# A change to a kernel

A Trainium2 kernel in raw Bass. Each change is traced through the code before it is run; then its result is given, and at the end why.

## The inputs

From the reference program:

~~~python
kernel_name = 'mk_adj_preln_d2_adj_r2_2d683a'
_drawn_inputs = setup_inputs
def setup_inputs(seed: int=0):
    np.random.seed(seed)
    _w = jnp.asarray
    def _rec_inputs():
        import jax
        import jax.numpy as jnp
        _gk = jax.random.key(seed)
        x = -0.000929 + 1 * jax.random.normal(jax.random.fold_in(_gk, 1), (4096, 128), jnp.float32)
        _a = jax.random.bernoulli(jax.random.fold_in(_gk, 2), 0.00390625, (4096, 4096))
        adj = _a.astype(jnp.int32)
        return (x, adj)
    x, adj = _rec_inputs()
    def _L0_gnn_setup():
        import jax
        import jax.numpy as jnp
        import numpy as np
        from jax import lax
        N = 4096
        F = 128
        CHUNK = 64
        key = jax.random.key(seed)
        kx, ka = jax.random.split(key)
        X = jax.random.normal(kx, (N, F), dtype=jnp.float32)
        adj = jax.random.randint(ka, (N, N), 0, 2, dtype=jnp.int32)
        return {'X': X, 'adj': adj}
    _L0_gnn_all = _L0_gnn_setup()
    _L0_gnn_in = {k: v for k, v in _L0_gnn_all.items() if k in ()}
    del _L0_gnn_all
    def _L1_gnn_setup():
        import jax, jax.numpy as jnp
        import numpy as np
        NEG_INF = -9000000000000000.0
        ALPHA = 0.2
        key = jax.random.key(seed)
        k1, k2, k3, k4 = jax.random.split(key, 4)
        N, F_IN, H, D = (4096, 128, 4, 32)
        h = jax.random.normal(k1, (N, F_IN), dtype=jnp.float32)
        adj = jax.random.randint(k2, (N, N), 0, 2, dtype=jnp.int32)
        W = jax.random.normal(k3, (F_IN, H * D), dtype=jnp.float32) * (1.0 / np.sqrt(F_IN))
        a = jax.random.normal(k4, (1, H, 2 * D), dtype=jnp.float32)
        return {'h': h, 'adj': adj, 'W': W, 'a': a}
    _L1_gnn_all = _L1_gnn_setup()
    _L1_gnn_in = {k: v for k, v in _L1_gnn_all.items() if k in ('W', 'a')}
    del _L1_gnn_all
    return {'x': x, 'adj': adj, 'L1_gnn_W': _L1_gnn_in['W'], 'L1_gnn_a': _L1_gnn_in['a']}
def setup_inputs(seed=0):
    import zlib
    import numpy as np
    out = dict(_drawn_inputs(seed))
    spreads = {}
    factors = {}
    for name, (base, spread) in spreads.items():
        noise = np.random.default_rng([zlib.crc32(name.encode()), seed]).standard_normal(out[name].shape)
        drawn = base * np.exp(spread * noise) if base else spread * noise
        out[name] = jnp.asarray(drawn.astype(out[name].dtype))
    for name, factor in factors.items():
        out[name] = (out[name] * factor).astype(out[name].dtype)
    return out
~~~

## The kernel

This version passes the check below. Parts that the changes do not touch are left out, as marked.

~~~python
import numpy as np
import concourse.bass as bass
from concourse import mybir
from contextlib import ExitStack
F32 = mybir.dt.float32
BF16 = mybir.dt.bfloat16
I32 = mybir.dt.int32
ALU = mybir.AluOpType
ACT = mybir.ActivationFunctionType
AX = mybir.AxisListType
P = 128
ROUNDS = 4
# ... lines 13 to 18 stand in the diff
def emit(nc, x_dram, adj_dram, w_dram, a_dram, out_dram):
    N, F = x_dram.shape
    H, D2 = a_dram.shape[1], a_dram.shape[2]
    D = D2 // 2
    NC = N // P
    GW = 512
    NG = N // GW
    GB = GW // P
    E = F + 2 * H
# ... lines 28 to 33 stand in the diff
        return ctx.enter_context(nc.semaphore(name))
    with ctx:
        def sb(name, shape, dt, where=ctx):
            return where.enter_context(nc.sbuf_tensor(name, shape, dt))
        banks = [ctx.enter_context(nc.psum_tensor(f"bank{i}", [P, 512], F32)) for i in range(8)]
        ident = sb("ident", [P, P], F32)
        xs = sb("xs", [P, NC, F], F32)
        w_ext = sb("w_ext", [P, E], F32)
        acc = sb("acc", [P, N], F32)
        stats = sb("stats", [P, NC, 6], F32)
# ... lines 44 to 46 left out
        def layernorm_relu(vec, link, h, sqrt_in_ready, sqrt_done, count):
            for b in range(NC):
                last = nc.vector.bn_stats(stats[:, b, :], xs[:, b, :])
            link(last)
            for b in range(NC):
                last = nc.vector.bn_aggr(mv[:, b, :], stats[:, b, :])
            link(last)
            nc.vector.tensor_scalar(rstd[:], mv[:, :, 1], EPS, None, ALU.add).then_inc(sqrt_in_ready, 1)
            link(nc.vector.tensor_tensor(h[:], xs[:], mv[:, :, 0:1].to_broadcast([P, NC, F]), ALU.subtract))
            vec.wait_ge(sqrt_done, count)
# ... lines 57 to 59 left out
        def linker(vec, s):
            count = [0]
            def link(ins):
                count[0] += 1
                ins.then_inc(s, 1)
                vec.wait_ge(s, count[0])
            return link
        first = ExitStack()
        with first:
# ... lines 69 to 74 left out
            with scope:
# ... lines 76 to 83 left out
                with nc.Block() as block:
                    @block.sync
                    def _(sp):
                        sp.dma_start(xs[:], x_view).then_inc(x_in, 16)
                        sp.dma_start(w_ext[:, 0:F], w_dram).then_inc(w_in, 16)
                        for s in range(2):
                            sp.dma_start(adjs[s][:], adj_chunks[s]).then_inc(adj_in[s], 16)
                        sp.wait_ge(a_zero, 1)
                        for k in range(2):
                            for hd in range(H):
                                sp.dma_start(a_diag[hd * D:(hd + 1) * D, k * H + hd:k * H + hd + 1],
                                             a_dram[0, hd, k * D:(k + 1) * D].unsqueeze(1)).then_inc(a_in, 16)
# ... lines 96 to 111 left out
                    def _(act):
                        act.wait_ge(wt_ps, 1)
                        nc.scalar.copy(wt[:], banks[0][:, 0:P]).then_inc(wt_sb, 1)
                        act.wait_ge(wa_ps, 1)
                        nc.scalar.copy(w_ext[:, F:E], banks[1][:, 0:2 * H]).then_inc(wa_sb, 1)
                        act.wait_ge(var_ready, 1)
                        nc.scalar.activation(rstd[:], rstd[:], ACT.Sqrt).then_inc(sqrt_done, 1)
                        act.wait_ge(wa_sb, 1)
                    @block.tensor
                    def _(pe):
                        pe.wait_ge(ident_built, 1)
                        pe.wait_ge(w_in, 16)
                        nc.tensor.transpose(banks[0][:, 0:P], w_ext[:, 0:F], ident[:]).then_inc(wt_ps, 1)
                        pe.wait_ge(wt_sb, 1)
                        pe.wait_ge(a_in, 16 * 2 * H)
                        nc.tensor.matmul(banks[1][:, 0:2 * H], wt[:], a_diag[:], start=True, stop=True).then_inc(wa_ps, 1)
                    @block.vector
                    def _(vec):
                        link = linker(vec, vec0)
                        link(nc.vector.memset(acc[:], 0.0))
                        vec.wait_ge(x_in, 16)
                        layernorm_relu(vec, link, h, var_ready, sqrt_done, 1)
                        for k in range(2):
                            link(nc.vector.tensor_copy(hparts[:, :, k, :], h[:]))
                            if k == 0:
                                link(nc.vector.tensor_tensor(h[:], h[:], hparts[:, :, k, :], ALU.subtract))
                        link(nc.vector.tensor_tensor(hparts[:, :, 2, :], h[:], hparts[:, :, 1, :], ALU.subtract))
            scope = ExitStack()
            with scope:
                adj16 = [sb(f"adj16_{i}", [P, GW], BF16, scope) for i in range(2)]
                mask_t = [sb(f"mask_t{i}", [P, N], BF16, scope) for i in range(2)]
                code = [sb(f"code{i}", [P, N], BF16, scope) for i in range(2)]
                hcur = [sb(f"hcur{i}", [P, 3, F], BF16, scope) for i in range(2)]
                pick = [[sb(f"pick{i}_{r}", [P, GW], BF16, scope) for r in range(ROUNDS)] for i in range(2)]
                opick = [sb(f"opick{g}", [P, GW], BF16, scope) for g in range(NG)]
                last_row = [sb(f"last_row{i}", [P, N // P], BF16, scope) for i in range(2)]
                rowmax = sb("rowmax", [P, 1], F32, scope)
                allmax = sb("allmax", [P, 1], F32, scope)
                top = [sb(f"top{i}", [1, 1], I32, scope) for i in range(2)]
                want = sb("want", [P, 1], F32, scope)
                adj16_ready = sem("adj16_ready")
                turned = sem("turned")
                mask_ready = sem("mask_ready")
                coded = sem("coded")
                code_ready = sem("code_ready")
# ... lines 157 to 162 stand in the diff
                last_in = [sem(f"last_in{i}") for i in range(2)]
                rowmax_ready, allmax_ready, top_ready = sem("rowmax_ready"), sem("allmax_ready"), sem("top_ready")
                o_pick, o_gathered, o_maxed, want_set = sem("o_pick"), sem("o_gathered"), sem("o_maxed"), sem("want_set")
                turn_ps = [banks[i][:, 0:GW // 2].bitcast(BF16) for i in range(2)]
                code_ps = [banks[2 + i] for i in range(2)]
                gath_ps = [banks[4 + r] for r in range(ROUNDS)]
                chunk = lambda t, s: 2 * t + s
                with nc.Block() as block:
                    @block.sync
                    def _(sp):
                        def serve(c, s, t, load):
# ... lines 174 to 179 stand in the diff
                        with sp.Fori(0, NC // 2 - 1) as t:
                            for s in range(2):
# ... lines 182 to 187 stand in the diff
                            u = NG * c + g
                            b = g % 2
                            if g == 0:
                                act.wait_ge(adj_in[s], 16 * (t + 1))
                            if reuse or g >= 2:
# ... lines 193 to 198 stand in the diff
                                act.wait_ge(chunk_done, c - 1)
                            nc.scalar.copy(code[s][:, g * GW:(g + 1) * GW], code_ps[b][:]).then_inc(code_ready, 1)
                            if g == 0:
                                nc.scalar.copy(hcur[s][:], hparts[:, bass.ts(c, 1), :, :] if not isinstance(c, int)
                                               else hparts[:, c:c + 1, :, :]).then_inc(hcur_ready, 1)
# ... lines 204 to 206 left out
                        with act.Fori(1, NC // 2) as t:
# ... lines 208 to 211 left out
                    def _(pe):
                        n_over = pe.alloc_register("pe_over")
                        pe.reg_mov(n_over, 0)
                        def front(c, s, g, reuse):
# ... lines 216 to 218 left out
                            if reuse or g >= 2:
                                pe.wait_ge(mask_ready, u - 1)
                            for k in range(GB):
                                last = nc.tensor.transpose(turn_ps[b][:, k * P:(k + 1) * P],
                                                           adj16[b][:, k * P:(k + 1) * P], ident16[:])
                            last.then_inc(turned, 1)
                            pe.wait_ge(mask_ready, u + 1)
                            if reuse or g >= 2:
                                pe.wait_ge(code_ready, u - 1)
# ... lines 228 to 241 left out
                        def more_rounds(c, s):
                            hold(pe, top_ready, c + 1, pe_passed)
                            high = pe.value_load(top[s][0:1, 0:1], min_val=0, max_val=2 * P)
                            with pe.If(high >= 2 * ROUNDS + 1):
                                hold(pe, maxed, ROUNDS * NG * (c + 1), pe_passed)
                                with pe.Fori(2 * ROUNDS + 1, high + 1, 2):
                                    before = pe.snap(n_over)
                                    for g in range(NG):
# ... lines 250 to 252 left out
                                        for k in range(3):
                                            last = nc.tensor.matmul(gath_ps[g % 4][:], hcur[s][:, k, :], opick[g][:],
                                                                    start=(k == 0), stop=(k == 2))
                                        last.then_inc(o_gathered, 1)
                                    pe.wait_ge(o_maxed, before + NG)
                                    pe.reg_add(n_over, n_over, NG)
                        def body(c, s, reuse, more):
                            for g in range(NG):
                                if more:
                                    front(c + 1, 1 - s, g, True)
                                gather(c, s, g, reuse)
                            more_rounds(c, s)
                        for g in range(NG):
                            front(0, 0, g, False)
                        body(0, 0, False, True)
                        body(1, 1, True, True)
                        with pe.Fori(1, NC // 2 - 1) as t:
                            for s in range(2):
                                body(chunk(t, s), s, True, True)
                        body(NC - 2, 0, True, True)
# ... lines 273 to 304 stand in the diff
                                nc.vector.tensor_reduce(rowmax[:], last_row[s][:], AX.X, ALU.max).then_inc(rowmax_ready, 1)
                            if g == 7:
# ... lines 307 to 316 stand in the diff
                            with vec.If(high >= 2 * ROUNDS + 1):
                                vec.reg_add(n_want, n_want, 1)
                                nc.vector.memset(want[:], float(2 * ROUNDS + 1)).then_inc(want_set, 1)
                                with vec.Fori(2 * ROUNDS + 1, high + 1, 2):
                                    before = vec.snap(n_over)
                                    turn = vec.snap(n_want)
                                    vec.wait_ge(want_set, turn)
                                    for g in range(NG):
                                        nc.vector.tensor_scalar(opick[g][:], code[s][:, g * GW:(g + 1) * GW],
                                                                want[:, 0:1], None, ALU.is_equal).then_inc(o_pick, 1)
                                    for g in range(NG):
                                        vec.wait_ge(o_gathered, before + g + 1)
                                        view = acc[:, g * GW:(g + 1) * GW]
                                        nc.vector.tensor_tensor(view, gath_ps[g % 4][:], view, ALU.max).then_inc(o_maxed, 1)
                                    vec.wait_ge(o_maxed, before + NG)
                                    vec.reg_add(n_over, n_over, NG)
                                    nc.vector.tensor_scalar(want[:], want[:], 2.0, None, ALU.add).then_inc(want_set, 1)
# ... lines 334 to 347 stand in the diff
            h2t = acc
            scope = ExitStack()
            with scope:
                h2 = sb("h2", [P, NC, F], F32, scope)
                x1_ps, x1_done, h2_ready, h2t_ps, h2t_done = (sem("x1_ps"), sem("x1_done"), sem("h2_ready"),
                                                              sem("h2t_ps"), sem("h2t_done"))
                vec2, var2_ready, sqrt2_done, wh_ps, wh_done = (sem("vec2"), sem("var2_ready"), sem("sqrt2_done"),
                                                                sem("wh_ps"), sem("wh_done"))
                NW = NC // 2
                with nc.Block() as block:
                    @block.tensor
                    def _(pe):
                        for g in range(NG):
                            if g >= 4:
                                pe.wait_ge(x1_done, g - 3)
                            for k in range(GB):
                                b = GB * g + k
                                last = nc.tensor.transpose(banks[g % 4][:, k * P:(k + 1) * P], acc[:, b * P:(b + 1) * P],
                                                           ident[:])
                            last.then_inc(x1_ps, 1)
                        pe.wait_ge(h2_ready, 1)
                        for g in range(NG):
# ... lines 370 to 374 left out
                            last.then_inc(h2t_ps, 1)
                        for w in range(NW):
                            pe.wait_ge(h2t_done, (2 * w) // GB + 1)
                            if w >= 4:
                                pe.wait_ge(wh_done, w - 3)
                            for k in range(2):
                                c = 2 * w + k
                                last = nc.tensor.matmul(banks[w % 4][:, k * E:(k + 1) * E], h2t[:, c * P:(c + 1) * P],
                                                        w_ext[:], start=True, stop=True)
                            last.then_inc(wh_ps, 1)
                    @block.vector
                    def _(vec):
                        link = linker(vec, vec2)
                        for g in range(NG):
                            vec.wait_ge(x1_ps, g + 1)
                            view = xs[:, GB * g:GB * (g + 1), :]
                            nc.vector.tensor_tensor(view, banks[g % 4][:].rearrange("p (b f) -> p b f", f=F), view,
                                                    ALU.add).then_inc(x1_done, 1)
                        vec.wait_ge(x1_done, NG)
                        layernorm_relu(vec, link, h2, var2_ready, sqrt2_done, 1)
                        vec.sem_inc(h2_ready, 1)
                    @block.scalar
                    def _(act):
                        act.wait_ge(var2_ready, 1)
                        nc.scalar.activation(rstd[:], rstd[:], ACT.Sqrt).then_inc(sqrt2_done, 1)
                        for g in range(NG):
                            act.wait_ge(h2t_ps, g + 1)
                            nc.scalar.copy(h2t[:, g * GW:(g + 1) * GW], banks[4 + g % 4][:]).then_inc(h2t_done, 1)
                        for w in range(NW):
                            act.wait_ge(wh_ps, w + 1)
# ... lines 405 to 411 stand in the diff
    adj_rows, out_rows = v["adj_rows"], v["out_rows"]
    scope = ExitStack()
    with scope:
        wrep = sb("wrep", [P, H, P], F32, scope)
        drow = sb("drow", [P, H, N], F32, scope)
        arow = sb("arow", [P, N], I32, scope)
        keep = sb("keep", [P, N], F32, scope)
        fill = sb("fill", [P, N], F32, scope)
        e = sb("e", [P, N], F32, scope)
# ... lines 421 to 426 left out
        neg = sb("neg", [P, F], F32, scope)
        wrep_ready, drow_ps, drow_done = sem("wrep_ready"), sem("drow_ps"), sem("drow_done")
        arow_in, arow_free, e_ready, p_ready, p_ps, p_evac, pv, vec3, s_elu, elu_exp, o_ready, stored = (
            sem(n) for n in ("arow_in", "arow_free", "e_ready", "p_ready", "p_ps", "p_evac", "pv", "vec3", "s_elu",
                             "elu_exp", "o_ready", "stored"))
        VL = 3 + 6 * H + 3
        with nc.Block() as block:
            @block.sync
            def _(sp):
                with sp.Fori(0, NC) as b:
                    sp.wait_ge(arow_free, b + 1)
                    sp.dma_start(arow[:], adj_rows[b]).then_inc(arow_in, 16)
                    sp.wait_ge(o_ready, b + 1)
                    sp.dma_start(out_rows[b], o[:]).then_inc(stored, 16)
                sp.wait_ge(stored, 16 * NC)
# ... lines 442 to 494 left out
                    def link(ins):
                        count[0] += 1
                        ins.then_inc(vec3, 1)
                        vec.wait_ge(vec3, VL * b + count[0])
# ... lines 499 to 542 left out
~~~

## The check

Each version is built for the chip and then run in the instruction-level simulator with its race detector on. The run must end, and the outputs must be finite and agree with the reference within bounds. A version can fail by a data race, a semaphore race, a deadlock, NaN or inf, wrong values, a read of memory that it has not written, or a refusal by the build. The simulator fills memory that was never written with NaN and refuses most reads of bytes that still belong to an earlier tile.

## Change 1, to the kernel above

~~~diff
--- before.py
+++ after.py
@@ -13,6 +13,8 @@
 EPS = 1e-5
 ALPHA = 0.2
 NEG_INF = 9000000000000000.0
+SPREAD = 60.0
+LARGEST = 1e6
 def hold(engine, semaphore, value, passed):
     engine.wait_ge(semaphore, value)
     engine.sem_inc(passed, 1)
@@ -28,6 +30,8 @@
     adj_chunks = adj_dram.rearrange("(b p) (c j) -> c p b j", p=P, j=P)
     adj_rows = adj_dram.rearrange("(b p) j -> b p j", p=P)
     x_view = x_dram.rearrange("(b p) f -> p b f", p=P)
+    mask_dram = nc.dram_tensor("mask_t_dram", (N, N), BF16, kind="Internal").ap()
+    mask_rows = mask_dram.rearrange("(c p) i -> c p i", p=P)
     out_rows = out_dram.rearrange("(b p) f -> b p f", p=P)
     ctx = ExitStack()
     def sem(name):
@@ -157,6 +161,7 @@
                 hcur_ready = sem("hcur_ready")
                 pick_ready = sem("pick_ready")
                 gathered = sem("gathered")
+                mask_out = [sem(f"mask_out{i}") for i in range(2)]
                 pool_passed, pe_passed, vec_passed = sem("pool_passed"), sem("pe_passed"), sem("vec_passed")
                 maxed = sem("maxed")
                 chunk_done = sem("chunk_done")
@@ -174,6 +179,8 @@
                             if load:
                                 sp.wait_ge(adj16_ready, NG * (c + 1))
                                 sp.dma_start(adjs[s][:], adj_chunks[c + 2]).then_inc(adj_in[s], 16)
+                            sp.wait_ge(mask_ready, NG * (c + 1))
+                            sp.dma_start(mask_rows[c], mask_t[s][:]).then_inc(mask_out[s], 16)
                             sp.wait_ge(code_ready, NG * (c + 1))
                             sp.dma_start(last_row[s][:], code[s][P - 1:P, :]
                                          ).then_inc(last_in[s], 16)
@@ -182,6 +189,8 @@
                                 serve(chunk(t, s), s, t, True)
                         for s in range(2):
                             serve(NC - 2 + s, s, NC // 2 - 1, False)
+                        for s in range(2):
+                            sp.wait_ge(mask_out[s], 16 * (NC // 2))
                     @block.scalar
                     def _(act):
                         def front(c, s, t, g, reuse):
@@ -193,6 +202,8 @@
                                 act.wait_ge(turned, u - 1)
                             nc.scalar.copy(adj16[b][:], adjs[s][:, GB * g:GB * (g + 1), :]).then_inc(adj16_ready, 1)
                             act.wait_ge(turned, u + 1)
+                            if reuse and g == 0:
+                                act.wait_ge(mask_out[s], 16 * t)
                             nc.scalar.copy(mask_t[s][:, g * GW:(g + 1) * GW], turn_ps[b]).then_inc(mask_ready, 1)
                             act.wait_ge(coded, u + 1)
                             if reuse and g == 0:
@@ -273,32 +284,22 @@
                         body(NC - 1, 1, True, False)
                     @block.gpsimd
                     def _(pool):
-                        def picks(c, s, g, reuse):
-                            u = NG * c + g
-                            if reuse or g >= 2:
-                                pool.wait_ge(gathered, ROUNDS * (u - 1))
-                            hold(pool, code_ready, u + 1, pool_passed)
-                            for r in range(ROUNDS):
-                                nc.gpsimd.tensor_scalar(pick[g % 2][r][:], code[s][:, g * GW:(g + 1) * GW],
-                                                        float(2 * r + 1), None, ALU.is_equal).then_inc(pick_ready, 1)
-                            if g == 5:
-                                hold(pool, rowmax_ready, c + 1, pool_passed)
-                                nc.gpsimd.partition_all_reduce(allmax[:], rowmax[:], P, bass.bass_isa.ReduceOp.max
-                                                               ).then_inc(allmax_ready, 1)
-                        for s in range(2):
-                            for g in range(NG):
-                                picks(s, s, g, s == 1)
-                        with pool.Fori(1, NC // 2) as t:
-                            for s in range(2):
-                                for g in range(NG):
-                                    picks(chunk(t, s), s, g, True)
+                        with pool.Fori(0, NC) as c:
+                            hold(pool, rowmax_ready, c + 1, pool_passed)
+                            nc.gpsimd.partition_all_reduce(allmax[:], rowmax[:], P, bass.bass_isa.ReduceOp.max
+                                                           ).then_inc(allmax_ready, 1)
                     @block.vector
                     def _(vec):
                         n_over = vec.alloc_register("vec_over")
                         vec.reg_mov(n_over, 0)
                         n_want = vec.alloc_register("vec_want")
                         vec.reg_mov(n_want, 0)
-                        def maxima(c, s, t, g):
+                        def pick_one(c, s, g, r):
+                            if r == 0:
+                                vec.wait_ge(code_ready, NG * c + g + 1)
+                            nc.vector.tensor_scalar(pick[g % 2][r][:], code[s][:, g * GW:(g + 1) * GW],
+                                                    float(2 * r + 1), None, ALU.is_equal).then_inc(pick_ready, 1)
+                        def maxima(c, s, t, g, nxt):
                             u = NG * c + g
                             if g == 2:
                                 vec.wait_ge(last_in[s], 16 * (t + 1))
@@ -307,10 +308,11 @@
                                 vec.wait_ge(allmax_ready, c + 1)
                                 nc.vector.tensor_copy(top[s][:], allmax[0:1, :]).then_inc(top_ready, 1)
                             for r in range(ROUNDS):
+                                if nxt is not None:
+                                    pick_one(*nxt, r)
                                 vec.wait_ge(gathered, ROUNDS * u + r + 1)
                                 view = acc[:, g * GW:(g + 1) * GW]
                                 nc.vector.tensor_tensor(view, gath_ps[r][:], view, ALU.max).then_inc(maxed, 1)
-                                vec.wait_ge(maxed, ROUNDS * u + r + 1)
                         def more_rounds(c, s):
                             hold(vec, top_ready, c + 1, vec_passed)
                             high = vec.value_load(top[s][0:1, 0:1], min_val=0, max_val=2 * P)
@@ -334,14 +336,19 @@
                                     vec.reg_add(n_want, n_want, 1)
                                 turn = vec.snap(n_want)
                                 hold(vec, want_set, turn, vec_passed)
-                        def body(c, s, t):
+                        def body(c, s, t, more=True):
                             for g in range(NG):
-                                maxima(c, s, t, g)
+                                nxt = (c, s, g + 1) if g < NG - 1 else (c + 1, 1 - s, 0) if more else None
+                                maxima(c, s, t, g, nxt)
                             more_rounds(c, s)
                             vec.sem_inc(chunk_done, 1)
-                        with vec.Fori(0, NC // 2) as t:
+                        for r in range(ROUNDS):
+                            pick_one(0, 0, 0, r)
+                        with vec.Fori(0, NC // 2 - 1) as t:
                             for s in range(2):
                                 body(chunk(t, s), s, t)
+                        body(NC - 2, 0, NC // 2 - 1)
+                        body(NC - 1, 1, NC // 2 - 1, False)
         second = ExitStack()
         with second:
             wh = sb("wh", [P, NC, E], F32, second)
@@ -405,7 +412,376 @@
                             nc.scalar.copy(wh[:, 2 * w:2 * w + 2, :],
                                            banks[w % 4][:, 0:2 * E].rearrange("p (k e) -> p k e", e=E)).then_inc(wh_done, 1)
                         act.wait_ge(wh_done, NW)
-            general_attention(nc, sem, sb, banks, locals())
+            gmax = sb("gmax", [P, 2 * H], F32, second)
+            flag = sb("flag", [P, 1], I32, second)
+            scope = ExitStack()
+            with scope:
+                lmax = sb("lmax", [P, 2 * H], F32, scope)
+                test = sb("test", [P, 3], F32, scope)
+                spread = sb("spread", [P, H], F32, scope)
+                vec4, lmax_ready, gmax_ready = sem("vec4"), sem("lmax_ready"), sem("gmax_ready")
+                with nc.Block() as block:
+                    @block.gpsimd
+                    def _(pool):
+                        pool.wait_ge(lmax_ready, 1)
+                        nc.gpsimd.partition_all_reduce(gmax[:], lmax[:], P, bass.bass_isa.ReduceOp.max).then_inc(gmax_ready, 1)
+                    @block.vector
+                    def _(vec):
+                        link = linker(vec, vec4)
+                        dst = wh[:, :, F + H:E].rearrange("p c h -> p h c")
+                        link(nc.vector.tensor_reduce(lmax[:, 0:H], dst, AX.X, ALU.max))
+                        link(nc.vector.tensor_reduce(lmax[:, H:2 * H], dst, AX.X, ALU.min, negate=True))
+                        vec.sem_inc(lmax_ready, 1)
+                        vec.wait_ge(gmax_ready, 1)
+                        link(nc.vector.tensor_tensor(spread[:], gmax[:, 0:H], gmax[:, H:2 * H], ALU.add))
+                        link(nc.vector.tensor_reduce(test[:, 0:1], spread[:], AX.X, ALU.max))
+                        link(nc.vector.tensor_reduce(test[:, 1:2], gmax[:], AX.X, ALU.max))
+                        link(nc.vector.tensor_scalar(test[:, 0:1], test[:, 0:1], SPREAD, None, ALU.is_le))
+                        link(nc.vector.tensor_scalar(test[:, 1:2], test[:, 1:2], LARGEST, None, ALU.is_le))
+                        link(nc.vector.tensor_tensor(flag[:], test[:, 0:1], test[:, 1:2], ALU.mult))
+            narrow = nc.values_load(flag[0:1, 0:1], min_val=0, max_val=1)
+            v = dict(locals())
+            with nc.If(narrow == 1):
+                factored_attention(nc, sem, sb, banks, v)
+            with nc.Else():
+                general_attention(nc, sem, sb, banks, v)
+def factored_attention(nc, sem, sb, banks, v):
+    N, F, H, D, NC, NG, GW, GB, E = (v[k] for k in ("N", "F", "H", "D", "NC", "NG", "GW", "GB", "E"))
+    wh, h2t, xs, w_ext, gmax = v["wh"], v["h2t"], v["xs"], v["w_ext"], v["gmax"]
+    mask_dram, out_dram = v["mask_dram"], v["out_dram"]
+    NP = H // 2
+    C1 = D + 1
+    C3 = 3 * C1
+    CG = 2 * C3
+    CM = 2 * C3 + 2
+    CV = 4 * C3 + 2
+    OB = (0, 3 * C3 + 2)
+    OD = (C3, 2 * C3 + 2)
+    OG = (0, 2 * C3 + 2)
+    PIECE = 8
+    NPC = NC // PIECE
+    NGB = 8
+    BIG = float(2 ** 30)
+    out_view = out_dram.rearrange("(b p) f -> p b f", p=P)
+    mask_view = mask_dram.rearrange("(c p) i -> p c i", p=P)
+    scope = ExitStack()
+    with scope:
+        vals = sb("vals", [P, NC * NP, CV], BF16, scope)
+        dcol = sb("dcol", [P, NC, H], F32, scope)
+        ndcol = sb("ndcol", [P, NC, H], F32, scope)
+        dbig = sb("dbig", [P, NC, H], F32, scope)
+        amul = sb("amul", [P, NC, H], F32, scope)
+        cmul = sb("cmul", [P, NC, H], F32, scope)
+        mean = sb("mean", [P, F], F32, scope)
+        wrep = sb("wrep2", [P, H, P], F32, scope)
+        prep = ExitStack()
+        with prep:
+            part = sb("part", [P, NC * NP, 2, C1], F32, prep)
+            bexp = sb("bexp", [P, NC, H], F32, prep)
+            dexp = sb("dexp", [P, NC, H], F32, prep)
+            z0 = sb("z0", [P, NC, H], F32, prep)
+            z5 = sb("z5", [P, NC, H], F32, prep)
+            zm = sb("zm", [P, NC, H], F32, prep)
+            ones = sb("ones", [P, P], F32, prep)
+            vec5, exp_in, exp_out, ones_ready, mean_ps, mean_done = (sem(n) for n in ("vec5", "exp_in", "exp_out",
+                                                                     "ones_ready", "mean_ps", "mean_done"))
+            full, high_done, rest_ready, mid_done, ones_col = (sem(n) for n in ("full", "high_done", "rest_ready", "mid_done", "ones_col"))
+            with nc.Block() as block:
+                @block.tensor
+                def _(pe):
+                    pe.wait_ge(ones_ready, 1)
+                    for c in range(NC):
+                        last = nc.tensor.matmul(banks[0][:, 0:F], ones[:], wh[:, c, 0:F], start=(c == 0), stop=(c == NC - 1))
+                    last.then_inc(mean_ps, 1)
+                @block.gpsimd
+                def _(pool):
+                    nc.gpsimd.memset(ones[:], 1.0).then_inc(ones_ready, 1)
+                    nc.gpsimd.memset(vals[:, :, OD[0] + C3:OD[0] + C3 + 1], 1.0).then_inc(ones_col, 1)
+                    nc.gpsimd.memset(vals[:, :, OD[0] + C3 + 1:OD[0] + C3 + 2], 0.0).then_inc(ones_col, 1)
+                    pool.wait_ge(ones_col, 2)
+                @block.scalar
+                def _(act):
+                    for n, t in enumerate((bexp, dexp, amul, cmul)):
+                        act.wait_ge(exp_in, n + 1)
+                        nc.scalar.activation(t[:], t[:], ACT.Exp).then_inc(exp_out, 1)
+                    act.wait_ge(mean_ps, 1)
+                    nc.scalar.mul(mean[:], banks[0][:, 0:F], 1.0 / N).then_inc(mean_done, 1)
+                    for q, off in enumerate((OB, OD)):
+                        act.wait_ge(full, q + 1)
+                        for k in range(2):
+                            nc.scalar.copy(vals[:, :, off[k]:off[k] + C1], part[:, :, k, :]).then_inc(high_done, 1)
+                        for k in range(2):
+                            act.wait_ge(rest_ready, 2 * q + k + 1)
+                            nc.scalar.copy(vals[:, :, off[k] + C1:off[k] + 2 * C1], part[:, :, k, :]).then_inc(mid_done, 1)
+                    act.wait_ge(mean_done, 1)
+                @block.vector
+                def _(vec):
+                    count = [0]
+                    def link(ins):
+                        count[0] += 1
+                        ins.then_inc(vec5, 1)
+                        vec.wait_ge(vec5, count[0])
+                    dmax = gmax[:, 0:H].unsqueeze(1).to_broadcast([P, NC, H])
+                    link(nc.vector.tensor_copy(dcol[:], wh[:, :, F + H:E]))
+                    link(nc.vector.tensor_tensor(bexp[:], dcol[:], dmax, ALU.subtract))
+                    link(nc.vector.tensor_scalar(dexp[:], bexp[:], ALPHA, None, ALU.mult))
+                    vec.sem_inc(exp_in, 2)
+                    link(nc.vector.tensor_scalar(ndcol[:], dcol[:], -1.0, None, ALU.mult))
+                    link(nc.vector.tensor_scalar(dbig[:], dcol[:], BIG, None, ALU.mult))
+                    link(nc.vector.tensor_tensor(z0[:], wh[:, :, F:F + H], dmax, ALU.add))
+                    link(nc.vector.tensor_scalar(z5[:], z0[:], ALPHA, None, ALU.mult))
+                    link(nc.vector.tensor_tensor(zm[:], z0[:], z5[:], ALU.max))
+                    link(nc.vector.tensor_tensor(amul[:], z0[:], zm[:], ALU.subtract))
+                    link(nc.vector.tensor_tensor(cmul[:], z5[:], zm[:], ALU.subtract))
+                    vec.sem_inc(exp_in, 2)
+                    link(nc.vector.tensor_copy(wrep[:], w_ext[:, F:F + H].unsqueeze(2).to_broadcast([P, H, P])))
+                    for q, (t, off) in enumerate(((bexp, OB), (dexp, OD))):
+                        vec.wait_ge(exp_out, q + 1)
+                        heads = part[:].rearrange("p (c a) k e -> p c (a k) e", c=NC)
+                        link(nc.vector.tensor_tensor(heads[:, :, :, 0:D], wh[:, :, 0:F].rearrange("p c (h e) -> p c h e", h=H),
+                                                     t[:].unsqueeze(3).to_broadcast([P, NC, H, D]), ALU.mult))
+                        link(nc.vector.tensor_copy(heads[:, :, :, D:C1], t[:].unsqueeze(3)))
+                        vec.sem_inc(full, 1)
+                        for k in range(2):
+                            vec.wait_ge(high_done, 2 * q + k + 1)
+                            link(nc.vector.tensor_tensor(part[:, :, k, :], part[:, :, k, :], vals[:, :, off[k]:off[k] + C1],
+                                                         ALU.subtract))
+                            vec.sem_inc(rest_ready, 1)
+                        for k in range(2):
+                            vec.wait_ge(mid_done, 2 * q + k + 1)
+                            link(nc.vector.tensor_tensor(vals[:, :, off[k] + 2 * C1:off[k] + C3], part[:, :, k, :],
+                                                         vals[:, :, off[k] + C1:off[k] + 2 * C1], ALU.subtract))
+        mask = sb("mask", [P, NC, GW], BF16, scope)
+        srow = sb("srow", [P, H, GW], F32, scope)
+        step = [sb(f"step{i}", [P, GW], BF16, scope) for i in range(4)]
+        hmat = [sb(f"hmat{i}", [P, GW], BF16, scope) for i in range(NGB)]
+        own = sb("own", [P, GB, 2 * CG], F32, scope)
+        all_ = sb("all", [P, GB, CM], F32, scope)
+        bsum = sb("bsum", [P, GB, 2, C1], F32, scope)
+        dsum = sb("dsum", [P, GB, 2, C3], F32, scope)
+        inv = sb("inv", [P, GB, 2], F32, scope)
+        empty = sb("empty", [P, GB], F32, scope)
+        o = sb("o2", [P, GB, F], F32, scope)
+        neg = sb("neg2", [P, GB, F], F32, scope)
+        mask_in = [sem(f"mask_in{i}") for i in range(NPC)]
+        piece_free = [sem(f"piece_free{i}") for i in range(NPC)]
+        srow_ps, srow_ready, srow_free = sem("srow_ps"), sem("srow_ready"), sem("srow_free")
+        step_ready, step_free = sem("step_ready"), sem("step_free")
+        hmat_ready, hmat_free = sem("hmat_ready"), sem("hmat_free")
+        swept, cleared, fin_free = sem("swept"), sem("cleared"), sem("fin_free")
+        den_ready, inv_ready, chain, gpass = sem("den_ready"), sem("inv_ready"), sem("chain"), sem("gpass")
+        neg_ready, neg_exp, o_ready, o_out = sem("neg_ready"), sem("neg_exp"), sem("o_ready2"), sem("o_out")
+        vpass, apass, ppass = sem("vpass"), sem("apass"), sem("ppass")
+        U = 2 * NC
+        def by_act(c, k):
+            return k == 1
+        with nc.Block() as block:
+            @block.sync
+            def _(sp):
+                def load(g, p):
+                    sp.dma_start(mask[:, p * PIECE:(p + 1) * PIECE, :],
+                                 mask_view[:, p * PIECE:(p + 1) * PIECE, bass.ts(g, GW)]).then_inc(mask_in[p], 16)
+                for p in range(NPC):
+                    load(0, p)
+                with sp.Fori(1, NG) as g:
+                    for p in range(NPC):
+                        sp.wait_ge(piece_free[p], g)
+                        load(g, p)
+                    sp.wait_ge(o_ready, g)
+                    sp.dma_start(out_view[:, bass.ts(g - 1, GB), :], o[:]).then_inc(o_out, 16)
+                sp.wait_ge(o_ready, NG)
+                sp.dma_start(out_view[:, (NG - 1) * GB:NG * GB, :], o[:]).then_inc(o_out, 16)
+                sp.wait_ge(o_out, 16 * NG)
+            @block.tensor
+            def _(pe):
+                def rows(g, a, static=False):
+                    for k in range(2):
+                        src = h2t[:, g * GW:(g + 1) * GW] if static else h2t[:, bass.ts(g, GW)]
+                        nc.tensor.matmul(banks[6 + k][:], wrep[:, 2 * a + k, :], src, start=True, stop=True).then_inc(srow_ps, 1)
+                def sweep(g, a, s, ahead):
+                    for c in range(NC):
+                        for k in range(2):
+                            pe.wait_ge(hmat_ready, U * s + 2 * c + k + 1)
+                            m = hmat[(2 * c + k) % NGB]
+                            for b in range(GB):
+                                if c == 0 and k == 0:
+                                    pe.wait_ge(cleared, 6 * s + b + 1)
+                                last = nc.tensor.matmul(banks[b][:, k * CG:(k + 1) * CG], m[:, b * P:(b + 1) * P],
+                                                        vals[:, NP * c + a, OG[k]:OG[k] + CG], start=(c == 0 and k == 0),
+                                                        stop=(c == NC - 1), skip_group_check=True)
+                            last.then_inc(hmat_free, 1)
+                        for b in range(GB):
+                            if c == 0 and b % 2 == 0:
+                                pe.wait_ge(cleared, 6 * s + 4 + b // 2 + 1)
+                            last = nc.tensor.matmul(banks[4 + b // 2][:, b % 2 * CM:(b % 2 + 1) * CM],
+                                                    mask[:, c, b * P:(b + 1) * P], vals[:, NP * c + a, OD[0]:OD[0] + CM],
+                                                    start=(c == 0 and b % 2 == 0), stop=(c == NC - 1), skip_group_check=True)
+                        if c == NC - 1:
+                            last.then_inc(swept, 1)
+                        if a == NP - 1 and c % PIECE == PIECE - 1:
+                            pe.sem_inc(piece_free[c // PIECE], 1) if c != NC - 1 else None
+                        if c == 20:
+                            ahead()
+                    if a == NP - 1:
+                        pe.wait_ge(swept, s + 1)
+                        pe.sem_inc(piece_free[NPC - 1], 1)
+                for a in range(NP):
+                    rows(0, a, True)
+                    pe.wait_ge(srow_ready, 2 * (a + 1))
+                with pe.Fori(0, NG - 1) as g:
+                    sweep(g, 0, 2 * g, lambda: None)
+                    def both():
+                        pe.wait_ge(srow_ready, 2 * NP * (g + 1))
+                        rows(g + 1, 0)
+                    sweep(g, 1, 2 * g + 1, both)
+                    pe.wait_ge(srow_ready, 2 * NP * (g + 1) + 2)
+                    rows(g + 1, 1)
+                sweep(NG - 1, 0, 2 * (NG - 1), lambda: None)
+                sweep(NG - 1, 1, 2 * (NG - 1) + 1, lambda: None)
+            @block.scalar
+            def _(act):
+                act.sem_inc(cleared, 6)
+                def rows(g, a, s):
+                    for k in range(2):
+                        act.wait_ge(srow_ps, 2 * s + k + 1)
+                        if k == 0:
+                            act.wait_ge(srow_free, s + 1)
+                        nc.scalar.copy(srow[:, 2 * a + k, :], banks[6 + k][:]).then_inc(srow_ready, 1)
+                def steps(s, a, c, k):
+                    n = NC * s + c
+                    act.wait_ge(step_free, n + 1)
+                    nc.scalar.activation(step[c % 4][:], srow[:, 2 * a + k, :], ACT.Relu, bias=dbig[:, c, 2 * a + k:2 * a + k + 1],
+                                         scale=BIG).then_inc(step_ready, 1)
+                def clear(s):
+                    act.wait_ge(fin_free, s + 1)
+                    hold(act, swept, s + 1, apass)
+                    for b in range(GB):
+                        nc.scalar.copy(own[:, b, :], banks[b][:, 0:2 * CG]).then_inc(cleared, 1)
+                    for b in range(2):
+                        nc.scalar.copy(all_[:, 2 * b:2 * b + 2, :],
+                                       banks[4 + b][:, 0:2 * CM].rearrange("p (b e) -> p b e", e=CM)).then_inc(cleared, 1)
+                def sweep(g, a, s, first=False):
+                    for c in range(NC):
+                        if c == 3 and not first:
+                            clear(s - 1)
+                        steps(s, a, c, 1)
+                def elu(g):
+                    act.wait_ge(neg_ready, g + 1)
+                    nc.scalar.activation(neg[:], neg[:], ACT.Exp).then_inc(neg_exp, 1)
+                for a in range(NP):
+                    rows(0, a, a)
+                sweep(0, 0, 0, True)
+                sweep(0, 1, 1)
+                rows(1, 0, 2)
+                rows(1, 1, 3)
+                with act.Fori(1, NG) as g:
+                    sweep(g, 0, 2 * g)
+                    elu(g - 1)
+                    sweep(g, 1, 2 * g + 1)
+                    with act.If(g < NG - 1):
+                        rows(g + 1, 0, 2 * g + 2)
+                        rows(g + 1, 1, 2 * g + 3)
+                clear(2 * NG - 1)
+                elu(NG - 1)
+            @block.vector
+            def _(vec):
+                vec.sem_inc(srow_free, 2)
+                vec.sem_inc(step_free, 4)
+                def sweep(g, a, s, first=False):
+                    vec.wait_ge(srow_ready, 2 * (s + 1))
+                    for c in range(NC):
+                        if a == 0 and c % PIECE == 0:
+                            vec.wait_ge(mask_in[c // PIECE], 16 * (g + 1))
+                        for k in range(2):
+                            n = U * s + 2 * c + k
+                            if not first or 2 * c + k >= NGB:
+                                vec.wait_ge(hmat_free, n + 1 - NGB)
+                            m = hmat[(2 * c + k) % NGB]
+                            if k == 1:
+                                vec.wait_ge(step_ready, NC * s + c + 1)
+                                nc.vector.tensor_tensor(m[:], step[c % 4][:], mask[:, c, :], ALU.min).then_inc(hmat_ready, 1)
+                                vec.wait_ge(hmat_ready, n + 1)
+                                vec.sem_inc(step_free, 1)
+                            else:
+                                nc.vector.scalar_tensor_tensor(m[:], srow[:, 2 * a + k, :], ndcol[:, c, 2 * a + k:2 * a + k + 1],
+                                                               mask[:, c, :], ALU.is_gt, ALU.mult).then_inc(hmat_ready, 1)
+                        if c == 12 and not first:
+                            invert(s - 1)
+                    vec.wait_ge(hmat_ready, U * (s + 1))
+                    vec.sem_inc(srow_free, 1)
+                def invert(s):
+                    vec.wait_ge(den_ready, s + 1)
+                    nc.vector.reciprocal(inv[:], bsum[:, :, :, D]).then_inc(inv_ready, 1)
+                sweep(0, 0, 0, True)
+                sweep(0, 1, 1)
+                with vec.Fori(1, NG) as g:
+                    sweep(g, 0, 2 * g)
+                    sweep(g, 1, 2 * g + 1)
+                invert(2 * NG - 1)
+            @block.gpsimd
+            def _(pool):
+                pool.sem_inc(fin_free, 1)
+                total = [0]
+                def finish(g, a, s, base, static):
+                    def link(ins):
+                        total[0] += 1
+                        ins.then_inc(chain, 1)
+                        hold(pool, chain, base + total[0], ppass) if not static else pool.wait_ge(chain, base + total[0])
+                    pool.wait_ge(cleared, 6 * (s + 2)) if static else hold(pool, cleared, 6 * (s + 2), ppass)
+                    amul_g = (amul[:, g * GB:(g + 1) * GB, :] if static else amul[:, bass.ts(g, GB), :])
+                    cmul_g = (cmul[:, g * GB:(g + 1) * GB, :] if static else cmul[:, bass.ts(g, GB), :])
+                    for k in range(2):
+                        h = 2 * a + k
+                        ob = OB[k] if k == 0 else OB[k] - 2
+                        od = OD[k] if k == 0 else OD[k] - 2
+                        md = k * (C3 + 2)
+                        bs, ds = bsum[:, :, k, :], dsum[:, :, k, :]
+                        link(nc.gpsimd.tensor_tensor(bs, own[:, :, ob + 2 * C1:ob + C3], own[:, :, ob + C1:ob + 2 * C1], ALU.add))
+                        link(nc.gpsimd.tensor_tensor(bs, bs, own[:, :, ob:ob + C1], ALU.add))
+                        link(nc.gpsimd.tensor_tensor(ds, all_[:, :, md:md + C3], own[:, :, od:od + C3], ALU.subtract))
+                        link(nc.gpsimd.tensor_tensor(ds[:, :, 0:C1], ds[:, :, 0:C1], ds[:, :, C1:2 * C1], ALU.add))
+                        link(nc.gpsimd.tensor_tensor(ds[:, :, 0:C1], ds[:, :, 0:C1], ds[:, :, 2 * C1:C3], ALU.add))
+                        link(nc.gpsimd.tensor_tensor(bs, bs, amul_g[:, :, h:h + 1].to_broadcast([P, GB, C1]), ALU.mult))
+                        link(nc.gpsimd.tensor_tensor(ds[:, :, 0:C1], ds[:, :, 0:C1],
+                                                     cmul_g[:, :, h:h + 1].to_broadcast([P, GB, C1]), ALU.mult))
+                        link(nc.gpsimd.tensor_tensor(bs, bs, ds[:, :, 0:C1], ALU.add))
+                    link(nc.gpsimd.tensor_scalar(empty[:], all_[:, :, C3], 0.0, None, ALU.is_equal))
+                    for k in range(2):
+                        h = 2 * a + k
+                        link(nc.gpsimd.tensor_tensor(bsum[:, :, k, D], bsum[:, :, k, D], empty[:], ALU.add))
+                        link(nc.gpsimd.tensor_tensor(dsum[:, :, k, 0:D], empty[:].unsqueeze(2).to_broadcast([P, GB, D]),
+                                                     mean[:, h * D:(h + 1) * D].unsqueeze(1).to_broadcast([P, GB, D]), ALU.mult))
+                        link(nc.gpsimd.tensor_tensor(bsum[:, :, k, 0:D], bsum[:, :, k, 0:D], dsum[:, :, k, 0:D], ALU.add))
+                    pool.sem_inc(den_ready, 1)
+                    pool.sem_inc(fin_free, 1)
+                    pool.wait_ge(inv_ready, s + 1) if static else hold(pool, inv_ready, s + 1, ppass)
+                    for k in range(2):
+                        h = 2 * a + k
+                        link(nc.gpsimd.tensor_tensor(o[:, :, h * D:(h + 1) * D], bsum[:, :, k, 0:D],
+                                                     inv[:, :, k:k + 1].to_broadcast([P, GB, D]), ALU.mult))
+                def output(g, base, static):
+                    def link(ins):
+                        total[0] += 1
+                        ins.then_inc(chain, 1)
+                        hold(pool, chain, base + total[0], ppass) if not static else pool.wait_ge(chain, base + total[0])
+                    link(nc.gpsimd.tensor_scalar(neg[:], o[:], 0.0, None, ALU.min))
+                    pool.sem_inc(neg_ready, 1)
+                    xsg = xs[:, g * GB:(g + 1) * GB, :] if static else xs[:, bass.ts(g, GB), :]
+                    link(nc.gpsimd.tensor_scalar(o[:], o[:], 0.0, -1.0, ALU.max, ALU.add))
+                    link(nc.gpsimd.tensor_tensor(o[:], o[:], xsg, ALU.add))
+                    pool.wait_ge(neg_exp, g + 1) if static else hold(pool, neg_exp, g + 1, ppass)
+                    link(nc.gpsimd.tensor_tensor(o[:], o[:], neg[:], ALU.add))
+                    pool.sem_inc(o_ready, 1)
+                finish(0, 0, 0, 0, True)
+                finish(0, 1, 1, 0, True)
+                output(0, 0, True)
+                LPG = total[0]
+                with pool.Fori(1, NG) as g:
+                    total[0] = 0
+                    hold(pool, o_out, 16 * g, ppass)
+                    finish(g, 0, 2 * g, LPG * g, False)
+                    finish(g, 1, 2 * g + 1, LPG * g, False)
+                    output(g, LPG * g, False)
 def general_attention(nc, sem, sb, banks, v):
     N, F, H, D, NC, NG, GW, GB, E = (v[k] for k in ("N", "F", "H", "D", "NC", "NG", "GW", "GB", "E"))
     wh, h2t, xs, ident, w_ext = v["wh"], v["h2t"], v["xs"], v["ident"], v["w_ext"]
~~~

### Trace

1. The hunks in order.
 - Constants `SPREAD`, `LARGEST`.
 - DRAM tensor `mask_t_dram`, view `mask_rows`.
 - Semaphores `mask_out[0..1]`.
 - Sync: a store of `mask_t[s]` to DRAM per chunk, and final waits on `mask_out`.
 - Scalar: a wait on `mask_out[s]` before `mask_t[s]` is rewritten.
 - GpSimd: `picks` removed; a loop of 32 all-reduces remains.
 - Vector: `pick_one` writes `pick[g%2][r]`; the wait on `maxed` after each maximum is removed; last chunks peeled.
 - After `wh`: `gmax`, `flag`, a runtime branch.
 - New `factored_attention`: `vals`, `mask`, `srow`, `step`, `hmat`, all eight banks, many semaphores.

2. Mask store. Sync waits `mask_ready, NG * (c + 1)`, so all eight copies of chunk c have landed. Is `mask_t[s]` overwritten while the store reads it? Chunk c = 2t+s waits `mask_out[s], 16 * t`. For c = 2, t = 1: one store on that parity. For c = 31, t = 15: fifteen stores. Each parity has its own semaphore, and the next store of that parity is issued only after the rewrite, so partial counts do not mix. The last waits ask 16*16 per parity, before any later read of the DRAM tensor. Closed by `act.wait_ge(mask_out[s], 16 * t)`.

3. Picks on VectorE. Group u writes the picks of u+1. Slot `pick[(g+1)%2][r]` was last read by the gather of u-1, round r. Vector waited `gathered` at ROUNDS*(u-1)+r+1 in the previous call, so that read is over. At g = 7 the next group is g = 0 of c+1, slot 0, last read at g = 6: the same argument. The code of chunk c+1 needs `chunk_done` at c only, and Vector has made c increments before body(c). PE issues `front(c + 1, ..., 0, True)` ahead of gather(c, 0), so no cycle shows. The peeled final body passes `more=False`, so no pick runs past chunk 31.

4. The all-reduce on GpSimd. `rowmax_ready` counts one per chunk, and Vector waits `allmax_ready, c + 1` at g = 7 before the next chunk rewrites `rowmax`. The all-reduce of c+1 needs a `rowmax` produced after the copy to `top` of chunk c was issued, on the same Vector queue; `hold(vec, top_ready, c + 1, vec_passed)` also stands between them. That closes `allmax`.

5. The removed `vec.wait_ge(maxed, ROUNDS * u + r + 1)`. For u = 0 the stream is now: pick(1,0), wait gathered 1, `acc[:, 0:512] = max(bank 4, acc[:, 0:512])`; pick(1,1), wait gathered 2, `acc[:, 0:512] = max(bank 5, acc[:, 0:512])`. The second maximum reads and writes the bytes the first wrote. Does gathered 2 imply that the first maximum completed? That gather uses bank 5 and pick(0,1), which was issued before the loop. Reuse of bank 5 can only demand the preceding group's round 1. PE's own wait lines in `gather` are left out, but they are unchanged, and neither the pick nor the bank of round 1 depends on maximum 0. Before the change the explicit wait ordered the pair; nothing printed now does.

6. Is queue order enough? The Trainium skill's VectorE page says the drain between Vector operations does not make a same-engine read-after-write safe, though it measured one intervening Vector operation as removing the stale read. A pick does intervene in most rounds. In the last group, c = 31, g = 7, `nxt` is None, so the four maxima follow each other with only `gathered` waits. No semaphore orders the pair in any group. Every other dependent Vector chain here uses `link`. This is a suspected unordered read-after-write on `acc`; whether the detector accepts the same queue as order is not shown, so it is not certain by itself.

7. The test on `gmax`. `dst` reduces over nodes into maximum and negated minimum, and the sum is the spread. With normalized, rectified rows and normal `a`, a spread of some tens below 60 is expected, so `narrow` is probably 1 and the factored branch runs. `flag` is written before the block ends.

8. Layout. H = 4, D = 32, so C1 = 33, C3 = 99, CG = 198, CM = 200, CV = 398. `OB` is (0, 299) and `OD` is (99, 200), with the ones and zeros at 198 and 199. Banks 0 to 3 take 396 fp32 columns and banks 4 and 5 take 400, both below 512. One start per bank at c = 0 clears the bits; the second column range then overwrites on its first visit. `finish` reads own at 297 and 198 for k = 1, which matches 198+99 and 198. Values close.

9. Space in the sweep: about 52 KB held from outside, about 56 KB for `vals` and its neighbours, about 70 KB for `mask`, `srow`, `hmat`, `own` and the rest. This is well below 208 KiB.

10. `hmat`, `step` and `srow`. `hmat_free` is asked at n+1-8, matching eight slots. `step_free` starts at 4 and Vector adds one only after `hmat_ready` at n+1, so a step is consumed first. Scalar reads the `srow` it wrote without a direct wait, but later sweeps obtain order through `step_ready` and `step_free`, or through `srow_ps`, which PE raises only after `srow_ready`. Rows s needs `srow_free` s+1: two are given at the start, then one per sweep. These close.

11. Reload of `mask`. Sync waits `piece_free[p]` at g and loads the next column group over `mask[:, 8p:8p+8, :]`. Readers are Vector, finished by `hmat_ready`, and PE, through `mask[:, c, b * P:(b + 1) * P]` as the stationary operand. When a = 1 and c = 7, PE issues four such matmuls with no increment, then at once `pe.sem_inc(piece_free[c // PIECE], 1)`. Does that increment wait for the matmuls? The last piece is handled otherwise: `pe.wait_ge(swept, s + 1)` precedes its increment. For c = 7, 15 and 23 no wait stands between.

12. The Trainium skill's PSUM page says that a sequencer-only instruction waits for prior engine instructions to be dispatched, not completed, and that an increment on one is no completion signal. The latest PE completion forced before the increment at c = 7 is of earlier work, since `hmat_ready` at 2c+2 concerns only Vector's product. So sync's `load(1, 0)` may write `mask[:, 7, :]` while PE still reads it. `o_ready` is waited only after the four loads of that g, so it offers no order either. This repeats for g = 1 to 7 and pieces 0 to 2.

13. Finishing chain. GpSimd waits `cleared` at 6(s+2), counting the initial six. `own` and `all_` are rewritten only after `fin_free`. `o` is rewritten after `o_out` at 16*g. At g = 1 that is the one store of group 0. No hang appears: Scalar's `clear` at c = 3 needs `swept` of the previous sweep, which PE can reach with the steps already issued.

14. Weighing. Values, space and counts look sound. Two accesses lack order: the chained maxima on `acc`, met first in the run, and the DMA over `mask` after a dispatch-time increment, which crosses engines and has no closing line. Either would be reported as a data race; the first is likely and the second holds on every trip. The forecast is a failure by data race.

Verdict before the run: it fails with a data race (chance of passing: 15 in 100).

### Result

The version failed with a data race.

~~~text
RaceCondition: Single-core race (core 0)
READ(acc) without proper synchronization with prior op WRITE(acc) which is DVE instruction #80, but this READ is only synchronized with DVE instructions through #76.
Prior Instruction I-2715 : DVE TensorTensor wait:S[gathered]>=R[DVE_tmp_2712] out=[dt.float32@acc_set:[[4096, 128], [1, 512]]] in=[dt.float32@bank4_set:[[512, 128], [1, 512]], dt.float32@acc_set:[[4096, 128], [1, 512]]] op=AluOpType.max  update:S[maxed]++1
Current Instruction I-2720 : DVE TensorTensor wait:S[gathered]>=R[DVE_tmp_2717] out=[dt.float32@acc_set:[[4096, 128], [1, 512]]] in=[dt.float32@bank5_set:[[512, 128], [1, 512]], dt.float32@acc_set:[[4096, 128], [1, 512]]] op=AluOpType.max  update:S[maxed]++1
~~~

## Trying a fix

Step 5 found it: I-2715 (`bank4`, DVE #80) and I-2720 (`bank5`) are consecutive maxima on `acc`, the latter synchronized only through #76. Restore the removed `maxed` wait, which also precedes `more_rounds`. Steps 11 and 12 found a kindred slip at `piece_free`, mended on the matmul.

~~~diff
--- before.py
+++ after.py
@@ -314,4 +314,5 @@
                                 view = acc[:, g * GW:(g + 1) * GW]
                                 nc.vector.tensor_tensor(view, gath_ps[r][:], view, ALU.max).then_inc(maxed, 1)
+                                vec.wait_ge(maxed, ROUNDS * u + r + 1)
                         def more_rounds(c, s):
                             hold(vec, top_ready, c + 1, vec_passed)
@@ -619,6 +620,6 @@
                         if c == NC - 1:
                             last.then_inc(swept, 1)
-                        if a == NP - 1 and c % PIECE == PIECE - 1:
-                            pe.sem_inc(piece_free[c // PIECE], 1) if c != NC - 1 else None
+                        if a == NP - 1 and c % PIECE == PIECE - 1 and c != NC - 1:
+                            last.then_inc(piece_free[c // PIECE], 1)
                         if c == 20:
                             ahead()
~~~

Each maximum now completes before the next one is issued, while the picks stay on Vector and still precede the `gathered` wait. `piece_free` for pieces 0 to 2 now follows the last matmul on the piece, with unchanged counts. No space is added and no cycle of waits shows. The remaining risk is a fault in `factored_attention`, which the first race kept from running, or one in lines left out. A pass is more likely than not. Chance of passing: 74 in 100.

The patched version passed the check.

The pass confirms that the restored `maxed` wait clears the reported race; the patched version was not run on a chip. The patch cures the fault. It gives up an overlap: a pick for the next round is no longer issued while the current maximum runs. Picks stay on Vector. The `piece_free` hunk replaces a dispatch-time increment with a completion one, but no run tested it alone, so no run shows whether the check demands it.

## Why change 1 failed

The rule comes from the message: the detector does not count the Vector queue's order as completion. The wait on `gathered` orders the gather and, by the message, the DVE instructions through #76; it does not order the maximum, #80. Before the change, `vec.wait_ge(maxed, ROUNDS * u + r + 1)` after each maximum protected `acc`, both within a group and at the chunk's end. Putting it back is a real ordering, not a silenced check.

On a chip the harm is unclear (not run). The Trainium skill says the drain does not make a same-engine read-after-write safe, yet one intervening Vector operation removed the stale read in its measurement. A pick stands between most maxima; in the last group, where `nxt` is None, none does.

The trace in hindsight. The forecast was right. Steps 5 and 6 decided it; step 6 left open whether queue order counts, and the message settles that it does not.

One sentence of step 6 is false: "Every other dependent Vector chain here uses `link`". `more_rounds` orders its accesses to `want` by `hold(vec, want_set, turn, vec_passed)` and `vec.wait_ge(want_set, turn)`, and its passes over `acc` by `vec.wait_ge(o_maxed, before + NG)`.

Steps 11 and 12 name a second fault, at c = 7, 15 and 23. The first run stopped earlier, and the patched version mends both places at once, so no run shows what the check would say of that one alone. Step 5 rested partly on left-out `gather` lines.

To carry over. When a wait between two Vector instructions is removed and the second reads or writes bytes that the first wrote, check that some remaining wait implies the first one's completion. A wait on the other operand's producer, where that runs on another engine, does so only where that producer itself came after the first one's completion. For a buffer released by a bare PE `sem_inc`, check that a completion wait or an explicit drain precedes it.
